# Bidirectional selective scan block followed by causal attention with routed expert projections

A Trainium2 kernel in raw Bass, and a series of changes to it. Each change is traced through the code, then its result is given.

The kernel runs eight batches as a software pipeline: `plan()` lays the work of three neighbouring batches out as pieces over 4 units of 16 steps, and every engine walks the same rows through `walk`. In each step `core` runs the state scan, with PE broadcasting a row into `bps`, ACT making `bbc` and `decay`, Pool making `binp`, and DVE scanning and reading out into `acc`. The other pieces (projections, gating, normalisation, routing, attention) share three PSUM banks, `side`, and a stage that takes a bank waits for the semaphore that `holder` names for the bank's earlier tenant. Cross-engine order comes from counting semaphores whose thresholds are mostly `done(b, per, i)`, that is `b * per + (i + 1)`. SP moves partial sums through `hyt` and `hy_d`, and the final sum for a batch is kept in `x2f` until attention adds its output to it.

## The inputs

The reference program's inputs, by name, type and shape:

~~~text
L0_attn_x: float32 [8, 1024, 256]
L0_attn_norm_g: float32 [256]
L0_attn_norm_b: float32 [256]
L0_attn_f_Win: float32 [1024, 256]
L0_attn_f_convw: float32 [512, 1, 4]
L0_attn_f_convb: float32 [512]
L0_attn_f_Wx: float32 [48, 512]
L0_attn_f_Wdt: float32 [512, 16]
L0_attn_f_bdt: float32 [512]
L0_attn_f_Alog: float32 [512, 16]
L0_attn_f_D: float32 [512]
L0_attn_f_Wout: float32 [256, 512]
L0_attn_b_Win: float32 [1024, 256]
L0_attn_b_convw: float32 [512, 1, 4]
L0_attn_b_convb: float32 [512]
L0_attn_b_Wx: float32 [48, 512]
L0_attn_b_Wdt: float32 [512, 16]
L0_attn_b_bdt: float32 [512]
L0_attn_b_Alog: float32 [512, 16]
L0_attn_b_D: float32 [512]
L0_attn_b_Wout: float32 [256, 512]
L0_ffn_sim_matrix: float32 [256, 16]
L0_ffn_gates: float32 [16]
L0_ffn_q_proj: float32 [16, 256, 64]
L0_ffn_k_proj: float32 [16, 256, 64]
L0_ffn_v_proj: float32 [16, 256, 64]
L0_ffn_o_proj: float32 [16, 64, 256]
L0_c: float32 [8, 256]
L0_wmod: float32 [256, 1536]
~~~

## The kernel

This version passes the check below. Parts that the changes do not touch are left out, as marked.

~~~python
from contextlib import ExitStack
import concourse.bass as bass
from concourse import mybir
F32 = mybir.dt.float32
ALU = mybir.AluOpType
ACT = mybir.ActivationFunctionType
AX = mybir.AxisListType.X
P = 128
B, L, D = 8, 1024, 256
DI, NS, NTAP, RANK = 512, 16, 4, 16
NE, HD = 16, 64
KD = D // P
J = DI // P
UL = 512
UT = UL // P
NT = L // P
NU = 4
STEPS = NU * NS
EC = 2
NCH = NE // EC
QW = 3 * HD
R_DT, R_B, R_C, XR = (0, 32), (32, 0), 64, 80
EPS = 1e-5
BIG = 1e30
RING = 4
SIDE = 3
PER = {
# ... lines 28 to 30 left out
def banks_of(stage, k):
# ... lines 32 to 37 left out
    return 1
def prep(db):
    o = [("x_ld", 0), ("p_st", 0), ("p_pw", 0), ("p_n", 0), ("p_h", 0), ("p_h", 1), ("p_n", 1), ("p_h", 2),
         ("p_h", 3), ("p_st2", 0), ("p_pw2", 0), ("p_base", 0), ("p_base", 1), ("p_base", 2), ("p_base", 3),
         ("p_xn", 0), ("p_T", 0), ("p_T", 1), ("p_xn", 1), ("p_T", 2), ("p_T", 3)]
    return [(a, db, 0, k) for a, k in o]
def pre(db, s):
    o = [("dg", 0), ("U", 0), ("U", 1), ("V", 0), ("dg", 1), ("U", 2), ("V", 1), ("dg", 2), ("U", 3), ("V", 2),
         ("dg", 3), ("V", 3), ("dg", 4), ("sl", 0), ("X", 0), ("C", 0), ("D", 0), ("D", 1), ("D", 2), ("D", 3),
         ("sp", 0), ("W", 0), ("ad", 0), ("dm", 0), ("W", 1), ("ad", 1), ("dm", 1), ("W", 2), ("ad", 2),
         ("dm", 2), ("W", 3), ("ad", 3), ("dm", 3)]
    return [(a, db, s, k) for a, k in o]
def gates(db, s):
    return [("Z", db, s, k) for k in range(J)] + [("zs", db, s, 0)]
def post(db, s):
    o = []
    for k in range(UT):
        o += [("bl", db, s, k), ("yT", db, s, k)]
        if k:
            o += [("yo", db, s, k - 1)]
    return o + [("yo", db, s, UT - 1)]
def ln2(db):
    o = [("l_ld", 0), ("l_st", 0), ("l_pw", 0), ("l_n", 0), ("l_h", 0), ("l_h", 1), ("l_n", 1), ("l_h", 2),
         ("l_T", 0), ("l_h", 3), ("l_T", 1), ("l_T", 2), ("l_T", 3), ("l_sq", 0), ("l_rn", 0), ("l_lg", 0),
         ("l_ge", 0), ("l_gt", 0)]
    return [(a, db, 0, k) for a, k in o]
def qkv(db, g0, g1):
    o = []
    for g in range(g0, g1):
        o += [("w_ld", db, 0, g)] + [("q", db, 0, 4 * g + i) for i in range(4)]
    return o
def attend(db, i0, i1):
    o = []
    for i in range(i0, i1):
        o += [(a, db, 0, i) for a in ("S", "E", "PT", "PV", "M", "OT", "FO")]
    return o
def mix(*lists):
    keyed = [((i + 1) / (len(x) + 1), n, i, p) for n, x in enumerate(lists) for i, p in enumerate(x)]
    return [k[3] for k in sorted(keyed, key=lambda k: k[:3])]
SLOTS = [[]] * NU
SLOTS[0] = post(-1, 3) + [("g_ld", 0, 0, 0)] + mix(gates(0, 0) + pre(0, 1), ln2(-1))
SLOTS[1] = post(0, 0) + mix(gates(0, 1) + pre(0, 2), qkv(-1, 0, 8))
SLOTS[2] = post(0, 1) + mix(gates(0, 2) + pre(0, 3), [("a_T", -1, 0, k) for k in range(4)] + attend(-1, 0, 6))
SLOTS[3] = attend(-1, 6, 8) + post(0, 2) + gates(0, 3) + prep(1) + pre(1, 0)
def spread(pieces, first):
    steps = [[] for _ in range(NS)]
    for i, p in enumerate(pieces):
        steps[first + i * (NS - first) // len(pieces)].append(p)
    return steps
def plan():
    every = [spread(x, 1) for x in SLOTS]
    flat = [p for slot in every for step in slot for p in step]
    rows = {
        "prologue": [[p for p in flat if p[1] == 1]],
        "first": [[p for p in step if p[1] >= 0] for slot in every for step in slot],
        "steady": [step for slot in every for step in slot],
        "last": [[p for p in step if p[1] <= 0] for slot in every for step in slot],
        "epilogue": [[p for p in flat if p[1] == -1]],
    }
    out, tenants = {}, [None] * SIDE
    for name, steps in rows.items():
        tenants = [t and (t[0], t[1] - 1, t[2], t[3]) for t in tenants]
        at_start, made = list(tenants), []
        turn = -sum(banks_of(p[0], p[3]) for step in steps for p in step) % SIDE
        for step in steps:
            row = []
            for p in step:
                got = []
                for _ in range(banks_of(p[0], p[3])):
                    got.append((turn % SIDE, tenants[turn % SIDE]))
                    tenants[turn % SIDE] = p
                    turn += 1
                row.append((p, got))
            made.append(row)
        if name == "steady":
            again = [t and (t[0], t[1] - 1, t[2], t[3]) for t in tenants]
            assert again == at_start, "a loop's turn must find the banks as the turn before it left them"
        out[name] = made
    return out
def done(b, per, i):
    return b * per + (i + 1)
def need(eng, sem, value):
    if isinstance(value, int) and value <= 0:
        return
    eng.wait_ge(sem, value)
def unit(s):
    back, half = s // 2, s % 2
    return back, half, (UL * half if not back else L - UL * (half + 1))
def tile_of(s, k):
    back, half, _ = unit(s)
    return NT - 1 - (UT * half + k) if back else UT * half + k
def program(nc, a, out, mod_d, hy_d):
    with ExitStack() as ctx:
        used = {}
        def sb(name, shape, dt=F32):
            n = 4
            for x in shape[1:]:
                n *= x
            used[name] = n
            return ctx.enter_context(nc.sbuf_tensor(name, shape, dt))
# ... lines 138 to 211 left out
        hT = [ctx.enter_context(nc.psum_tensor(f"hT{i}", [P, 512], F32)) for i in range(UT)]
        bps = ctx.enter_context(nc.psum_tensor("bps", [P, 512], F32))
        side = [ctx.enter_context(nc.psum_tensor(f"side{i}", [P, 512], F32)) for i in range(SIDE)]
        sems = {}
        def sem(name):
            if name not in sems:
                sems[name] = ctx.enter_context(nc.semaphore(name))
            return sems[name]
# ... lines 220 to 241 left out
                                                  sem("mixed"), sem("final"))
        s_c, s_pc, s_ac, s_vc, s_pec = (sem("consts"), sem("pool_once"), sem("act_once"), sem("dve_once"),
                                        sem("pe_once"))
        NGATE = 22
        tk_["l_lg"] = s_gate
        def wait_apart(eng, *waits):
            waits = [(sm, v if isinstance(v, int) else eng.compute_val(v)) for sm, v in waits]
            eng.wait_ge(s_c, 1)
            for sm, v in waits:
                need(eng, sm, v)
        def holder(tenant, b):
            if tenant is None:
                return s_c, 1
            st, db, s, k = tenant
            if st in ("U", "V", "W", "D", "Z", "yT", "yo"):
                k = 4 * s + k
            elif st in ("X", "C"):
                k = s
            if st == "q":
                return s_qst, done(b + db, 4 * PER[st], 4 * k + 3)
            per = NGATE if st == "l_lg" else PER[st]
            return tk_[st], done(b + db, per, k)
        PLAN = plan()
        WEIGHTS = []
        def walk(eng, stages, core, flush):
            def pieces(row, b, seg):
                for (st, db, s, k), got in row:
                    if st in stages:
                        stages[st](b + db, s, k, [side[i] for i, _ in got], [(t, b) for _, t in got], seg)
            def body(b, seg):
                for i, row in enumerate(PLAN[seg]):
                    pieces(row, b, seg)
                    core(b, i // NS, i % NS, seg)
            pieces(PLAN["prologue"][0], -1, "prologue")
            core(-1, NU - 1, NS, "prologue")
            body(0, "first")
            with eng.Fori(1, B - 1) as b:
                body(b, "steady")
            body(B - 1, "last")
            flush()
            pieces(PLAN["epilogue"][0], B, "epilogue")
        block = ctx.enter_context(nc.Block())
        @block.sync
        def _(sp):
            n = 0
            pairs = []
            for i, d in enumerate("fb"):
                pairs += [(win[i][:], a[f"win_{d}"]), (wdt[i], a[f"wdt_{d}"]), (wout[i][:], a[f"wout_{d}"]),
                          (convw[i][:], a[f"convw_{d}"]), (vecs[i][:], a[f"vecs_{d}"]),
                          (aneg[i][:], a[f"alog_{d}"])]
            pairs += [(norm[:], a["norm"]), (simraw, a["sim"]), (cT, a["cT"]), (wmod, a["wmod"]),
# ... lines 293 to 297 left out
            for i, d in enumerate("fb"):
                for r, c in ((R_DT[i], 0), (R_B[i], RANK), (R_C, RANK + NS)):
                    sp.dma_start(wx[i][:, :, r:r + NS], a[f"wx_{d}"][:, :, c:c + NS]).then_inc(s_w, 16)
                    n += 16
            WEIGHTS.append(n)
# ... lines 303 to 305 left out
            def row(b, m0, m1):
                return mod_d[bass.ds(b, 1), m0:m1, :].partition_broadcast(P).rearrange("p a m c -> p (a m) c")
            def tokens(t, b):
                return t[bass.ds(b, 1), :, :].rearrange("a (t p) c -> p (a t) c", p=P)
            def token_tile(t, b, k):
                return t[bass.ds(b, 1), k * P:(k + 1) * P, :].rearrange("a p c -> p (a c)")
            def x_ld(b, s, k, *_):
                need(sp, pe_["FO"], done(b - 2, PER["FO"], NT - 1))
                need(sp, s_base, (b) * 16)
                sp.dma_start(bufx[:], tokens(a["x"], b)).then_inc(s_x, 16)
                need(sp, s_pb, done(b - 1, 4, 3))
                sp.dma_start(modp[:], row(b, 0, 3)).then_inc(s_modp, 16)
            def p_base(b, s, k, *_):
                if k == 3:
                    need(sp, s_pb, done(b, 4, 3))
                    sp.dma_start(tokens(hy_d, b), bufx[:]).then_inc(s_base, 16)
            def g_ld(b, s, k, *_):
                need(sp, tk_["yo"], done(b - 1, PER["yo"], 15))
                sp.dma_start(ga_bc[:], row(b, 2, 3).rearrange("p m c -> p (m c)")).then_inc(s_ga, 16)
            def bl(b, s, k, *_):
                back, half, _0 = unit(s)
                waits = [(s_yadd, done(b, 16, 4 * s + k - 2))]
                if back:
                    waits += [(x, 16 * done(b, 4, 3)) for x in s_hys]
                else:
                    waits += [(s_base, (b + 1) * 16), (s_hys[k % 2], 16 * done(b, 4, 2 * s + k // 2 - 1))]
                wait_apart(sp, *waits)
                sp.dma_start(hyt[:, k % 2, :], token_tile(hy_d, b, tile_of(s, k))).then_inc(s_hyl[k % 2], 16)
            def yo(b, s, k, *_):
                if not unit(s)[0]:
                    need(sp, s_yadd, done(b, 16, 4 * s + k))
                    sp.dma_start(token_tile(hy_d, b, tile_of(s, k)), hyt[:, k % 2, :]).then_inc(s_hys[k % 2], 16)
            def l_ld(b, s, k, *_):
                sp.dma_start(modl[:], row(b, 3, 5)).then_inc(s_modl, 16)
                sp.dma_start(gb_bc[:], row(b, 5, 6).rearrange("p m c -> p (m c)")).then_inc(s_gb, 16)
            def w_ld(b, s, g, *_):
                if g >= 2:
                    need(sp, pe_["q"], done(b, 32, 4 * (g - 2) + 3))
                sp.dma_start(wq[:, g % 2], a["wqkv"][g]).then_inc(s_wq[g % 2], 16)
            def a_T(b, s, k, *_):
                if k == 0:
                    need(sp, pe_["q"], done(b, 32, 31))
                    sp.dma_start(wo[:], a["wo"]).then_inc(s_wo, 16)
            def FO(b, s, k, *_):
                need(sp, s_fadd, done(b, 8, k))
                sp.dma_start(token_tile(out, b, k), ft[:, k % 2, :]).then_inc(s_out[k % 2], 16)
            walk(sp, {"x_ld": x_ld, "p_base": p_base, "g_ld": g_ld, "bl": bl, "yo": yo, "l_ld": l_ld,
                      "w_ld": w_ld, "a_T": a_T, "FO": FO}, lambda *_: None, lambda: None)
            for q in range(2):
                sp.wait_ge(s_out[q], 16 * B * NT // 2)
                sp.wait_ge(s_hys[q], 16 * B * 4)
        @block.tensor
        def _(pe):
            def take(tenants):
                for t, b in tenants:
                    need(pe, *holder(t, b))
# ... lines 362 to 370 left out
            mm.then_inc(s_pec, 1)
            def p_T(b, s, i, bk, tn, seg):
                take(tn)
                need(pe, s_pxn, done(b, 2, i // 2))
                for k in range(KD):
                    for q in range(2):
                        mm = pe.transpose(bk[0][:, 256 * k + P * q:256 * k + P * (q + 1)],
                                          bufh[:, 2 * i + q, k * P:(k + 1) * P], ident[:])
                mm.then_inc(pe_["p_T"], 1)
            def U(b, s, j, bk, tn, seg):
                back, half, lo = unit(s)
# ... lines 382 to 404 left out
            def X(b, s, _k, bk, tn, seg):
                take(tn)
                need(pe, s_sl, done(b, 4, s))
                for j in range(J):
                    mm = pe.matmul(bk[0][0:XR, :], wx[s // 2][:, j, :], us[:, j, :], start=(j == 0), stop=(j == J - 1))
                mm.then_inc(pe_["X"], 1)
            def C(b, s, _k, bk, tn, seg):
                wait_apart(pe, holder(*tn[0]), (tk_["X"], done(b, 4, s)))
                for t in range(UT):
                    mm = pe.transpose(bk[0][:, t * NS:(t + 1) * NS], xd[R_C:R_C + NS, s % 2, t * P:(t + 1) * P],
                                      ident[R_C:R_C + NS, R_C:R_C + NS])
                mm.then_inc(pe_["C"], 1)
            def Dt(b, s, j, bk, tn, seg):
                take(tn)
                need(pe, tk_["X"], done(b, 4, s))
                r = R_DT[s // 2]
                pe.matmul(bk[0][:], wdt[s // 2][:, j * P:(j + 1) * P], xd[r:r + RANK, s % 2, :],
                          start=True, stop=True).then_inc(pe_["D"], 1)
            def Z(b, s, j, bk, tn, seg):
# ... lines 424 to 429 left out
                mm.then_inc(pe_["Z"], 1)
            def yT(b, s, k, bk, tn, seg):
                take(tn)
                need(pe, s_acc, done(b, 4 * STEPS, 4 * NS * s + 4 * NS - 1))
                for j in range(J):
                    mm = pe.transpose(bk[0][:, j * P:(j + 1) * P], acc[:, s % 2, k, j * P:(j + 1) * P], ident[:])
                mm.then_inc(pe_["yT"], 1)
            def yo(b, s, k, bk, tn, seg):
                take(tn)
                need(pe, tk_["yT"], done(b, 16, 4 * s + k))
                for j in range(J):
                    mm = pe.matmul(bk[0][:, 0:D], yg[:, k % 2, j, :], wout[s // 2][:, j, :], start=(j == 0),
                                   stop=(j == J - 1))
                mm.then_inc(pe_["yo"], 1)
            def l_T(b, s, i, bk, tn, seg):
                take(tn)
                need(pe, s_lh, done(b, 4, i))
                for k in range(KD):
                    for q in range(2):
                        mm = pe.transpose(bk[0][:, 256 * k + P * q:256 * k + P * (q + 1)],
                                          bufh[:, 2 * i + q, k * P:(k + 1) * P], ident[:])
                mm.then_inc(pe_["l_T"], 1)
            def l_lg(b, s, _k, bk, tn, seg):
                take(tn)
                need(pe, tk_["l_T"], done(b, 4, 3))
                for t in range(NT):
                    for k in range(KD):
                        mm = pe.matmul(bk[0][:, t * NE:(t + 1) * NE], h2T[:, k, t * P:(t + 1) * P], simn[:, k, :],
                                       start=(k == 0), stop=(k == KD - 1))
                mm.then_inc(pe_["l_lg"], 1)
            def q(b, s, i, bk, tn, seg):
                g, pair = i // 4, i % 4
# ... lines 462 to 469 left out
            def a_T(b, s, i, bk, tn, seg):
                wait_apart(pe, holder(*tn[0]), (s_qst, done(b, 128, 127)))
                for w in range(2):
                    for h in range(2):
                        mm = pe.transpose(bk[0][0:HD, 256 * w + P * h:256 * w + P * (h + 1)],
                                          qkvb[:, 2 * i + h, w * HD:(w + 1) * HD], ident[:])
                mm.then_inc(pe_["a_T"], 1)
            def S(b, s, i, bk, tn, seg):
                take(tn)
                need(pe, tk_["a_T"], done(b, 4, 3))
                for h in range(len(bk)):
                    w = min((i + 1) * P - 512 * h, 512)
                    mm = pe.matmul(bk[h][:, 0:w], qkT[0:HD, 0, i * P:(i + 1) * P], qkT[0:HD, 1, 512 * h:512 * h + w],
                                   start=True, stop=True)
                mm.then_inc(pe_["S"], 1)
# ... lines 485 to 490 left out
            def PV(b, s, i, bk, tn, seg):
                take(tn)
                need(pe, tk_["PT"], done(b, 8, i))
                for k in range(i + 1):
                    mm = pe.matmul(bk[0][:, 0:HD], probT[:, k, :], qkvb[:, k, 2 * HD:3 * HD], start=(k == 0),
                                   stop=(k == i))
                mm.then_inc(pe_["PV"], 1)
# ... lines 498 to 503 left out
            def FO(b, s, i, bk, tn, seg):
                take(tn)
                need(pe, tk_["OT"], done(b, 8, i))
                need(pe, s_wo, 16 * (b + 1))
                for k in range(NT):
                    mm = pe.matmul(bk[0][:, 0:D], probT[:, k, :], wo[:, k, :], start=(k == 0), stop=(k == NT - 1))
                mm.then_inc(pe_["FO"], 1)
            def turn(b, i):
                need(pe, s_scan, done(b, 4 * STEPS, 4 * i + 3))
                for t in range(UT):
# ... lines 514 to 516 left out
                    mm.then_inc(s_turn, 1)
            def core(b, s, n, seg):
                i = NS * s + n
                nxt = i + 1 if seg != "prologue" else i
                if not (seg == "last" and nxt == STEPS):
                    m, r = nxt % NS, R_B[nxt // NS % NU // 2]
                    need(pe, tk_["X"], done(b, 4, nxt // NS))
                    need(pe, s_bc, done(b, STEPS, nxt - 1))
                    pe.matmul(bps[:], ident[r:r + NS, r + m:r + m + 1].to_broadcast([NS, P]),
                              xd[r:r + NS, (nxt // NS) % 2, :], start=True, stop=True).then_inc(s_bp, 1)
                if seg != "prologue" and not (seg == "first" and i == 0):
                    turn(b, i - 1)
# ... lines 529 to 534 left out
        def _(act):
# ... lines 536 to 542 left out
            ins.then_inc(s_ac, 1)
            def p_T(b, s, i, bk, tn, seg):
                act.wait_ge(pe_["p_T"], done(b, 4, i))
                for k in range(KD):
                    ins = act.activation(xnT[:, k, 256 * i:256 * (i + 1)], bk[0][:, 256 * k:256 * (k + 1)], ACT.Identity,
                                         bias=norm[:, 1, k:k + 1], scale=norm[:, 0, k:k + 1])
                ins.then_inc(tk_["p_T"], 1)
            def U(b, s, j, bk, tn, seg):
                half = s % 2
# ... lines 552 to 556 left out
            def V(b, s, j, bk, tn, seg):
                act.wait_ge(pe_["V"], done(b, 16, 4 * s + j))
                need(act, s_dm, done(b, 16, 4 * s - 1))
                act.activation(us[:, j, :], bk[0][:], ACT.Identity, bias=vecs[s // 2][:, 0, j:j + 1])\
                   .then_inc(tk_["V"], 1)
            def sl(b, s, k, bk, tn, seg):
                act.wait_ge(tk_["V"], done(b, 16, 4 * s + 3))
                act.activation(us[:], us[:], ACT.Silu).then_inc(s_sl, 1)
            def W(b, s, j, bk, tn, seg):
                act.wait_ge(pe_["W"], done(b, 16, 4 * s + j))
                need(act, pe_["yT"], done(b, 16, 4 * s - 5))
                act.activation(acc[:, s % 2, :, j * P:(j + 1) * P], bk[0][:].rearrange("p (t d) -> p t d", t=UT),
                               ACT.Copy).then_inc(tk_["W"], 1)
            def X(b, s, k, bk, tn, seg):
                act.wait_ge(pe_["X"], done(b, 4, s))
                act.activation(xd[:, s % 2, :], bk[0][0:XR, :], ACT.Copy).then_inc(tk_["X"], 1)
            def C(b, s, k, bk, tn, seg):
                act.wait_ge(pe_["C"], done(b, 4, s))
                need(act, s_acc, done(b, 4 * STEPS, 4 * NS * (s - 1) - 1))
                act.activation(ct[:, s % 2].rearrange("p t n -> p (t n)"), bk[0][:, 0:UT * NS], ACT.Copy)\
                   .then_inc(tk_["C"], 1)
# ... lines 578 to 583 left out
            def sp_(b, s, k, bk, tn, seg):
                v = dtb[:, s % 2]
                act.wait_ge(tk_["D"], done(b, 16, 4 * s + 3))
                act.activation(v, v, ACT.Exp, scale=-1.0).then_inc(s_sp0, 1)
                act.wait_ge(s_sp0, done(b, 4, s))
                act.activation(v, v, ACT.Ln, bias=one[:, 0:1]).then_inc(s_sp1, 1)
            def Z(b, s, j, bk, tn, seg):
                act.wait_ge(pe_["Z"], done(b, 16, 4 * s + j))
                need(act, tk_["yT"], done(b, 16, 4 * s - 1))
                act.activation(sz[:, j, :], bk[0][:], ACT.Copy).then_inc(tk_["Z"], 1)
            def zs(b, s, k, bk, tn, seg):
                act.wait_ge(tk_["Z"], done(b, 16, 4 * s + 3))
                act.activation(sz[:], sz[:], ACT.Silu).then_inc(s_zs, 1)
            def l_T(b, s, i, bk, tn, seg):
                act.wait_ge(pe_["l_T"], done(b, 4, i))
                act.activation(h2T[:, :, 256 * i:256 * (i + 1)], bk[0][:].rearrange("p (k t) -> p k t", k=KD),
                               ACT.Copy).then_inc(tk_["l_T"], 1)
            def l_sq(b, s, k, bk, tn, seg):
                act.wait_ge(s_lh, done(b, 4, 3))
                act.wait_ge(s_base, 16 * (b + 2) if seg != "epilogue" else 16 * B)
                for t in range(NT):
                    ins = act.activation(junk[:, t, :], bufh[:, t, :], ACT.Square, accum_out=ve[:, 3, t:t + 1])
                ins.then_inc(s_sq, 1)
            def l_ge(b, s, k, bk, tn, seg):
                act.wait_ge(s_gate, done(b, NGATE, NGATE - 1))
                act.activation(gt[0], gt[0], ACT.Exp).then_inc(s_gexp, 1)
            def a_T(b, s, i, bk, tn, seg):
                act.wait_ge(pe_["a_T"], done(b, 4, i))
                act.activation(qkT[0:HD, :, 256 * i:256 * (i + 1)], bk[0][0:HD, :].rearrange("p (k t) -> p k t", k=2),
                               ACT.Copy).then_inc(tk_["a_T"], 1)
            def E(b, s, i, bk, tn, seg):
                act.wait_ge(tk_["S"], done(b, 8, i))
                v = prob[:, 0:(i + 1) * P]
                act.activation(v, v, ACT.Exp, bias=mxs[:, 3:4], scale=HD ** -0.5, accum_out=rsum[:, 0:1])\
                   .then_inc(s_exp, 1)
            def PT(b, s, i, bk, tn, seg):
                act.wait_ge(pe_["PT"], done(b, 8, i))
                for h in range(len(bk)):
                    w = min(i + 1 - 4 * h, 4)
                    ins = act.activation(probT[:, 4 * h:4 * h + w, :],
                                         bk[h][:, 0:w * P].rearrange("p (k t) -> p k t", k=w), ACT.Copy)
                ins.then_inc(tk_["PT"], 1)
            def OT(b, s, i, bk, tn, seg):
                act.wait_ge(pe_["OT"], done(b, 8, i))
                for h in range(2):
                    ins = act.activation(probT[:, 4 * h:4 * h + 4, :], bk[h][:].rearrange("p (k t) -> p k t", k=4),
                                         ACT.Copy)
                ins.then_inc(tk_["OT"], 1)
            def core(b, s, n, seg):
                i = NS * s + n
                nxt = i + 1 if seg != "prologue" else i
                if not (seg == "last" and nxt == STEPS):
                    act.wait_ge(s_bp, done(b, STEPS, nxt))
                    need(act, s_in, done(b, 4 * STEPS, 4 * (nxt - 2) + 3))
                    act.activation(bbc[:, nxt % 2, :], bps[:], ACT.Copy).then_inc(s_bc, 1)
                if seg == "prologue":
                    return
                if n == 0:
                    act.wait_ge(s_ad, done(b, 16, 4 * s + 3))
                for j in range(J):
                    r = 4 * i + j
                    need(act, s_scan, done(b, 4 * STEPS, r - RING))
                    act.activation(decay[:, r % RING, :], dtb[:, s % 2, j, :], ACT.Exp,
                                   scale=aneg[s // 2][:, j, n:n + 1]).then_inc(s_dec, 1)
            walk(act, {"p_T": p_T, "U": U, "V": V, "sl": sl, "W": W, "X": X, "C": C, "D": Dt, "sp": sp_, "Z": Z,
                       "zs": zs, "l_T": l_T, "l_sq": l_sq, "l_ge": l_ge, "a_T": a_T, "E": E, "PT": PT, "OT": OT},
                 core, lambda: None)
        @block.gpsimd
        def _(pool):
            for i in range(2):
                ins = pool.memset(wx[i][:], 0.0)
            ins.then_inc(s_pc, 1)
            pool.memset(ident[:], 0.0)
            pool.memset(causal[:], 0.0)
            pool.memset(zero3[:], 0.0)
            pool.memset(ones, 1.0)
            pool.memset(mhalf[:], -0.5)
            pool.memset(one[:], 1.0).then_inc(s_pc, 1)
            pool.wait_ge(s_pc, 2)
            pool.affine_select(out=ident[:], in_=ident[:], compare_op=ALU.not_equal, fill=1.0, base=0,
                               pattern=[[-1, P]], channel_multiplier=1)
            pool.affine_select(out=causal[:], in_=causal[:], compare_op=ALU.is_ge, fill=-BIG, base=0,
# ... lines 666 to 672 left out
            pool.wait_ge(s_pc, 4)
            pool.tensor_scalar(simrn, simrn, 1e12, None, ALU.min).then_inc(s_pc, 1)
            pool.wait_ge(s_pc, 5)
            pool.tensor_tensor(simn[:], simraw, simrn.unsqueeze(1).broadcast_to([P, KD, NE]), ALU.mult)\
                .then_inc(s_pc, 1)
            pool.wait_ge(s_vc, 9)
            def power(mv, w, b, s_in_, s_mid, s_end):
                wait_apart(pool, (s_in_, done(b, 1, 0)))
                pool.tensor_scalar(ve[:, w, :], mv[:, :, 1], EPS, None, ALU.add).then_inc(s_mid, 1)
                pool.wait_ge(s_mid, done(b, 1, 0))
                pool.tensor_tensor(rsx[:, w, :], ve[:, w, :], mhalf[:, 0:NT], ALU.pow).then_inc(s_end, 1)
            def p_pw(b, *_):
                power(mvx, 0, b, s_aggx, s_pwv, s_pw)
            def p_pw2(b, *_):
                power(mvh, 1, b, s_aggh, s_pw2v, s_pw2)
            def l_pw(b, *_):
                power(mvl, 2, b, s_aggl, s_pw3v, s_pw3)
            def modulate(b, i, mod, s_mid, s_end):
                v = bufh[:, 2 * i:2 * i + 2, :]
                pool.tensor_tensor(v, v, mod[:, 1:2, :].broadcast_to([P, 2, D]), ALU.mult).then_inc(s_mid, 1)
                pool.wait_ge(s_mid, done(b, 4, i))
                pool.tensor_tensor(v, v, mod[:, 0:1, :].broadcast_to([P, 2, D]), ALU.add).then_inc(s_end, 1)
            def p_h(b, s, i, *_):
                pool.wait_ge(s_pn, done(b, 2, i // 2))
                pool.wait_ge(s_modp, 16 * (b + 1))
                modulate(b, i, modp, s_ph1, s_ph)
# ... lines 699 to 718 left out
            def ad(b, s, j, *_):
                pool.wait_ge(s_sp1, done(b, 4, s))
                pool.tensor_tensor(dtb[:, s % 2, j, :], dtb[:, s % 2, j, :], dub[:, s % 2, j, :], ALU.add)\
                    .then_inc(s_ad, 1)
            def dm(b, s, j, *_):
                pool.wait_ge(s_ad, done(b, 16, 4 * s + j))
                pool.tensor_tensor(dub[:, s % 2, j, :], dtb[:, s % 2, j, :], us[:, j, :], ALU.mult).then_inc(s_dm, 1)
            def yo(b, s, k, *_):
                back = s // 2
                pool.wait_ge(tk_["yo"], done(b, 16, 4 * s + k))
                pool.wait_ge(s_hyl[k % 2], 16 * done(b, 8, 2 * s + k // 2))
                dst = x2f[:, tile_of(s, k), :] if back else hyt[:, k % 2, :]
                pool.tensor_tensor(dst, hyt[:, k % 2, :], ytmp[:], ALU.add).then_inc(s_yadd, 1)
            def l_h(b, s, i, *_):
                pool.wait_ge(s_ln, done(b, 2, i // 2))
                pool.wait_ge(s_modl, 16 * (b + 1))
                modulate(b, i, modl, s_lh1, s_lh)
            def l_rn(b, *_):
                pool.wait_ge(s_sq, done(b, 1, 0))
                pool.tensor_tensor(rsx[:, 3, :], ve[:, 3, :], mhalf[:, 0:NT], ALU.pow).then_inc(s_rn1, 1)
                wait_apart(pool, (s_rn1, done(b, 1, 0)))
                pool.tensor_scalar(rsx[:, 3, :], rsx[:, 3, :], 1e12, None, ALU.min).then_inc(s_rn, 1)
            def M(b, s, i, *_):
                pool.wait_ge(tk_["PV"], done(b, 8, i))
                pool.tensor_tensor(prob.rearrange("p (e d) -> p e d", e=NE),
                                   attn[:].unsqueeze(1).broadcast_to([P, NE, HD]),
                                   rw[:, i, :].unsqueeze(2).broadcast_to([P, NE, HD]), ALU.mult).then_inc(s_mix, 1)
            def FO(b, s, i, *_):
                pool.wait_ge(tk_["FO"], done(b, 8, i))
                pool.tensor_tensor(ft[:, i % 2, :], ft[:, i % 2, :], x2f[:, i, :], ALU.add).then_inc(s_fadd, 1)
            def core(b, s, n, seg):
                if seg == "prologue":
                    return
                i = NS * s + n
                if n == 0:
                    pool.wait_ge(s_dm, done(b, 16, 4 * s + 3))
                pool.wait_ge(s_bc, done(b, STEPS, i))
                for j in range(J):
                    r = 4 * i + j
                    need(pool, s_scan, done(b, 4 * STEPS, r - RING))
                    pool.tensor_tensor(binp[:, r % RING, :], dub[:, s % 2, j, :], bbc[:, i % 2, :], ALU.mult)\
                        .then_inc(s_in, 1)
# ... lines 761 to 763 left out
        def _(dve):
# ... lines 765 to 804 left out
            def normalise(dst, src, mv, w, i, s_end):
                for t in range(4 * i, 4 * i + 4):
                    ins = dve.tensor_scalar(dst[:, t, :], src[:, t, :], mv[:, t, 0:1], rsx[:, w, t:t + 1],
                                            ALU.subtract, ALU.mult)
                ins.then_inc(s_end, 1)
            def p_st(b, *_):
                dve.wait_ge(s_x, 16 * (b + 1))
                stats(bufx, mvx, b, s_stx, s_aggx)
            def p_n(b, s, i, *_):
                dve.wait_ge(s_pw, done(b, 1, 0))
                need(dve, pe_["p_T"], done(b - 1, 4, 3))
                normalise(bufh, bufx, mvx, 0, i, s_pn)
            def p_st2(b, *_):
                dve.wait_ge(s_ph, done(b, 4, 3))
                stats(bufh, mvh, b, s_sth, s_aggh)
            def p_xn(b, s, i, *_):
                dve.wait_ge(s_pw2, done(b, 1, 0))
                dve.wait_ge(s_pb, done(b, 4, 2 * i + 1))
                normalise(bufh, bufh, mvh, 1, i, s_pxn)
            def yT(b, s, k, bk, *_):
                back, half, lo = unit(s)
                at = (tile_of(s, k) - lo // P) * P
                dve.wait_ge(pe_["yT"], done(b, 16, 4 * s + k))
                dve.wait_ge(s_zs, done(b, 4, s))
                need(dve, pe_["yo"], done(b, 16, 4 * s + k - 2))
                y = bk[0][:].rearrange("p (j t) -> p j t", j=J)
                dve.tensor_tensor(yg[:, k % 2], y[:, :, ::-1] if back else y, sz[:, :, at:at + P], ALU.mult)\
                   .then_inc(tk_["yT"], 1)
            def yo(b, s, k, bk, *_):
                dve.wait_ge(pe_["yo"], done(b, 16, 4 * s + k))
                need(dve, s_yadd, done(b, 16, 4 * s + k - 1))
                dve.wait_ge(s_ga, 16 * (b + 1))
                dve.tensor_tensor(ytmp[:], bk[0][:, 0:D], ga_bc[:], ALU.mult).then_inc(tk_["yo"], 1)
            def l_st(b, *_):
                dve.wait_ge(s_yadd, done(b, 16, 15))
                stats(x2f, mvl, b, s_stl, s_aggl)
            def l_n(b, s, i, bk, tn, seg):
                dve.wait_ge(s_pw3, done(b, 1, 0))
                dve.wait_ge(pe_["p_T"], 4 * B if seg == "epilogue" else done(b + 1, 4, 3))
                normalise(bufh, x2f, mvl, 2, i, s_ln)
            def l_lg(b, s, _k, bk, tn, seg):
                at = [0]
                def step(ins):
                    ins.then_inc(s_gate, 1)
                    dve.wait_ge(s_gate, done(b, NGATE, at[0]))
                    at[0] += 1
                def over(v):
                    return v.unsqueeze(2).broadcast_to([P, NT, NE])
                def experts(v):
                    return v.unsqueeze(1).broadcast_to([P, NT, NE])
                G, LG, ON, K, S1, S2 = gt
                m0, m1, m2 = small[:, 0, :], small[:, 1, :], small[:, 2, :]
                dve.wait_ge(pe_["l_lg"], done(b, 1, 0))
                dve.wait_ge(s_rn, done(b, 1, 0))
                dve.wait_ge(s_base, 16 * B if seg == "epilogue" else 16 * (b + 2))
                step(dve.tensor_tensor(LG, bk[0][:, 0:NT * NE].rearrange("p (t e) -> p t e", t=NT),
                                       over(rsx[:, 3, :]), ALU.mult))
# ... lines 862 to 891 left out
            def q(b, s, i, bk, *_):
                g, pair = i // 4, i % 4
                dve.wait_ge(pe_["q"], done(b, 32, i))
                if i == 0:
                    dve.wait_ge(pe_["l_T"], done(b, 4, 3))
                    dve.wait_ge(s_sq, done(b, 1, 0))
                for e in range(EC):
                    for h in range(2):
                        t, ex = 2 * pair + h, EC * g + e
                        v, src, w = qkvb[:, t, :], bk[h][:, e * QW:(e + 1) * QW], rw[:, t, ex:ex + 1]
                        if ex == 0:
                            ins = dve.tensor_scalar(v, src, w, None, ALU.mult)
                        else:
                            dve.wait_ge(s_qst, done(b, 128, 4 * i + 2 * e + h - 2 if e else 4 * (i - 4) + 2 + h))
                            ins = dve.scalar_tensor_tensor(v, src, w, v, ALU.mult, ALU.add)
                        ins.then_inc(s_qst, 1)
            def S(b, s, i, bk, tn, seg):
                dve.wait_ge(pe_["S"], done(b, 8, i))
                if i:
                    dve.wait_ge(pe_["OT"], done(b, 8, i - 1))
                if i == 0:
                    dve.wait_ge(s_gate2, done(b, 4, 3))
                for h in range(len(bk)):
                    w = min(i * P - 512 * h, 512)
                    if w > 0:
                        dve.tensor_copy(prob[:, 512 * h:512 * h + w], bk[h][:, 0:w])
                o = (i * P) % 512
                dve.tensor_tensor(prob[:, i * P:(i + 1) * P], bk[-1][:, o:o + P], causal[:], ALU.add).then_inc(s_s, 1)
                dve.wait_ge(s_s, done(b, 16, 2 * i))
                dve.tensor_reduce(mxs[:, 2:3], prob[:, 0:(i + 1) * P], AX, ALU.max).then_inc(s_s, 1)
                dve.wait_ge(s_s, done(b, 16, 2 * i + 1))
                if i:
                    dve.wait_ge(s_exp, done(b, 8, i - 1))
                dve.tensor_scalar(mxs[:, 3:4], mxs[:, 2:3], -(HD ** -0.5), None, ALU.mult).then_inc(tk_["S"], 1)
            def PV(b, s, i, bk, tn, seg):
                dve.wait_ge(s_exp, done(b, 8, i))
                dve.reciprocal(rsum[:, 1:2], rsum[:, 0:1]).then_inc(s_ri, 1)
                dve.wait_ge(s_ri, done(b, 8, i))
                dve.wait_ge(pe_["PV"], done(b, 8, i))
                if i:
                    dve.wait_ge(s_mix, done(b, 8, i - 1))
                dve.tensor_scalar(attn[:], bk[0][:, 0:HD], rsum[:, 1:2], None, ALU.mult).then_inc(tk_["PV"], 1)
            def FO(b, s, i, bk, tn, seg):
                dve.wait_ge(pe_["FO"], done(b, 8, i))
                if i < 2:
                    dve.wait_ge(s_pb, 4 * B if seg == "epilogue" else done(b + 1, 4, 3))
                if i >= 2 or seg == "epilogue":
                    dve.wait_ge(s_out[i % 2], 16 * done(b, 4, i // 2 - 1))
                dve.wait_ge(s_gb, 16 * (b + 1))
                dve.tensor_tensor(ft[:, i % 2, :], bk[0][:, 0:D], gb_bc[:], ALU.mult).then_inc(tk_["FO"], 1)
            def read_out(b, i, t):
                s, n = i // NS if i >= 0 else NU - 1, i % NS
                dve.wait_ge(s_turn, done(b, 4 * STEPS, 4 * i + t))
                if n == 0:
                    dve.wait_ge(tk_["W"], done(b, 16, 4 * (i // NS) + 3))
                    dve.wait_ge(tk_["C"], done(b, 4, i // NS))
                need(dve, s_acc, done(b, 4 * STEPS, 4 * (i - 1) + t))
                dve.scalar_tensor_tensor(acc[:, s % 2, t, :], hT[t][:], ct[:, s % 2, t, n:n + 1], acc[:, s % 2, t, :],
                                         ALU.mult, ALU.add).then_inc(s_acc, 1)
            def core(b, s, n, seg):
                if seg == "prologue":
                    return
                i, half = NS * s + n, s % 2
                for j in range(J):
                    r = 4 * i + j
                    dve.wait_ge(s_dec, done(b, 4 * STEPS, r))
                    dve.wait_ge(s_in, done(b, 4 * STEPS, r))
                    if j == 0:
                        need(dve, s_turn, done(b, 4 * STEPS, 4 * (i - 2) + 3))
                        if half:
                            dve.wait_ge(s_car, done(b, 2 * NS, NS * (s // 2) + n))
                    first = carry[:, j, n:n + 1] if half else 0.0
                    dve.tensor_tensor_scan(hst[:, i % 2, j, :], decay[:, r % RING, :], binp[:, r % RING, :], first,
                                           ALU.mult, ALU.add).then_inc(s_scan, 1)
                    if not (seg == "first" and i == 0):
                        read_out(b, i - 1, j)
                if not half:
                    dve.wait_ge(s_scan, done(b, 4 * STEPS, 4 * i + 3))
                    dve.tensor_copy(carry[:, :, n], hst[:, i % 2, :, UL - 1]).then_inc(s_car, 1)
            walk(dve, {"p_st": p_st, "p_n": p_n, "p_st2": p_st2, "p_xn": p_xn, "yT": yT, "yo": yo, "l_st": l_st,
                       "l_n": l_n, "l_lg": l_lg, "l_gt": l_gt, "q": q, "S": S, "PV": PV, "FO": FO},
                 core, lambda: [read_out(B - 1, STEPS - 1, t) for t in range(UT)])
def kernel(**inputs):
# ... lines 975 to 978 left out
    def blocks(w):
        return w.reshape(-1, P, w.shape[-1]).transpose(1, 0, 2)
# ... lines 981 to 1001 left out
    aps = {k: nc.dram_tensor(f"in_{k}", v.shape, F32, kind="ExternalInput").ap() for k, v in arr.items()}
    out = nc.dram_tensor("out", (B, L, D), F32, kind="ExternalOutput").ap()
    mod_d = nc.dram_tensor("mod_scratch", (B, 6, D), F32).ap()
    hy_d = nc.dram_tensor("partial_scratch", (B, L, D), F32).ap()
# ... lines 1006 to 1009 left out
~~~

## The check

Each version is built for the chip and then run in the instruction-level simulator with its race detector on. The run must end, and the outputs must be finite and agree with the reference within bounds. A version can fail by a data race (a PSUM bank conflict among them), a semaphore race, a deadlock, NaN or inf, wrong values, a read of memory that it has not written, or a refusal by the build. The simulator fills memory that was never written with NaN and refuses most reads of bytes that still belong to an earlier tile.

## Change 1, to the kernel above

~~~diff
--- before.py
+++ after.py
@@ -78,7 +78,7 @@
 SLOTS[0] = post(-1, 3) + [("g_ld", 0, 0, 0)] + mix(gates(0, 0) + pre(0, 1), ln2(-1))
 SLOTS[1] = post(0, 0) + mix(gates(0, 1) + pre(0, 2), qkv(-1, 0, 8))
 SLOTS[2] = post(0, 1) + mix(gates(0, 2) + pre(0, 3), [("a_T", -1, 0, k) for k in range(4)] + attend(-1, 0, 6))
-SLOTS[3] = attend(-1, 6, 8) + post(0, 2) + gates(0, 3) + prep(1) + pre(1, 0)
+SLOTS[3] = post(0, 2) + mix(gates(0, 3), attend(-1, 6, 8)) + prep(1) + pre(1, 0)
 def spread(pieces, first):
     steps = [[] for _ in range(NS)]
     for i, p in enumerate(pieces):
~~~

The change moves the last two attention tiles in `SLOTS[3]` from before `post(0, 2)` to after it, interleaved with `gates(0, 3)`. Two things are to be checked: whether the `side` banks still pass between tenants without a circular wait, and whether `FO` reads tiles 6 and 7 of `x2f` before `yo` of the next batch writes them.

Every engine walks one `PLAN`, and the change only reorders pieces inside `SLOTS[3]`. `mix` keeps each list's own order, so `S` to `FO` still follow one another. ACT's `Z` for unit 3 waits for `tk_["yT"]` at `done(b, 16, 11)`, the last `yT` of `post(0, 2)`, which stands earlier. `x_ld` waits for `pe_["FO"]` of tile 7, still ahead of `prep(1)`. Bank waits point backward in the common order, so no circle forms.

Pool's `yo` writes `x2f[:, tile_of(s, k), :]` when `back` is set. For unit 2, `tile_of` is 7 - k, so `post(0, 2)` writes tiles 7, 6, 5 and 4 of batch b. Pool's `FO` for batch b-1 reads `x2f[:, i, :]` with i = 6 and 7 and now comes after all four. The Trainium skill, "TensorE: Matmul & The Clock Gate", states that GPSIMD is strict FIFO per Q7 core, and both instructions use the same partitions.

Nothing makes `yo` wait for that `FO`. From turn b = 1 on, tiles 6 and 7 of batch b-1 receive batch b's sums, so finite but wrong values are stored for batches 0 to 6.

Verdict: it gives wrong values.

Result: the version gave wrong values.

~~~text
output 0 (8, 1024, 256): relative error 5.780e-01 (under 2e-2 is asked for); farthest at (0, 785, 188): 5458.39697265625 for 111.30757141113281
~~~

## Change 2, to the kernel above

~~~diff
--- before.py
+++ after.py
@@ -324,12 +324,16 @@
                 sp.dma_start(ga_bc[:], row(b, 2, 3).rearrange("p m c -> p (m c)")).then_inc(s_ga, 16)
             def bl(b, s, k, *_):
                 back, half, _0 = unit(s)
-                waits = [(s_yadd, done(b, 16, 4 * s + k - 2))]
+                last = 16 * done(b, 4, 2 * s + k // 2 - 1)
+                if not isinstance(last, int):
+                    last = sp.compute_val(last)
+                need(sp, s_yadd, done(b, 16, 4 * s + k - 2))
                 if back:
-                    waits += [(x, 16 * done(b, 4, 3)) for x in s_hys]
+                    for q in range(2):
+                        need(sp, s_hys[q], 16 * done(b, 4, 3))
                 else:
-                    waits += [(s_base, (b + 1) * 16), (s_hys[k % 2], 16 * done(b, 4, 2 * s + k // 2 - 1))]
-                wait_apart(sp, *waits)
+                    need(sp, s_base, (b + 1) * 16)
+                    need(sp, s_hys[k % 2], last)
                 sp.dma_start(hyt[:, k % 2, :], token_tile(hy_d, b, tile_of(s, k))).then_inc(s_hyl[k % 2], 16)
             def yo(b, s, k, *_):
                 if not unit(s)[0]:
~~~

The change replaces `wait_apart` in `bl` with separate `need` calls, only the `s_hys` threshold `last` being computed ahead. Two things are to be checked: whether the value computed into `last` is still intact and correct when the wait on `s_hys[k % 2]` uses it, and whether the load into `hyt` still follows every earlier access to that half and every store to `hy_d` it reads.

In forward units `last` is 16(4b + 2s + k // 2): the half `k % 2` has had four stores in each earlier batch and 2s + k // 2 in this one, 16 each. Inside the loop `sp.compute_val(last)` makes it a value before the other `need` calls lower their own expressions. The removed `wait_apart` kept its first computed value across two more `compute_val` calls and a wait, so such a value outlives both. No line reassigns `last`, and backward units do not use it. The wait gets the right number.

Pool's `yo` two pieces earlier used the same half, and `s_yadd` at `done(b, 16, 4 * s + k - 2)` counts it. For s = 0, k = 0 that is 16b - 1, piece 14 of the previous batch, also half 0; in batch 0 it is negative and `need` returns. The earlier store out of the half is covered by `last`, or in backward units by 64(b + 1).

Forward loads read the `p_base` store, covered by `s_base` at 16(b + 1). Backward loads read forward stores, and both `s_hys` at 64(b + 1) cover all eight. The dropped `s_c` wait concerns constants, which this transfer does not touch.

Verdict: it passes the check.

Result: the version passed the check.

## Change 3, to the kernel above

~~~diff
--- before.py
+++ after.py
@@ -907,8 +907,7 @@
                         ins.then_inc(s_qst, 1)
             def S(b, s, i, bk, tn, seg):
                 dve.wait_ge(pe_["S"], done(b, 8, i))
-                if i:
-                    dve.wait_ge(pe_["OT"], done(b, 8, i - 1))
+                need(dve, pe_["OT"], done(b, 8, i - 1))
                 if i == 0:
                     dve.wait_ge(s_gate2, done(b, 4, 3))
                 for h in range(len(bk)):
@@ -920,8 +919,7 @@
                 dve.wait_ge(s_s, done(b, 16, 2 * i))
                 dve.tensor_reduce(mxs[:, 2:3], prob[:, 0:(i + 1) * P], AX, ALU.max).then_inc(s_s, 1)
                 dve.wait_ge(s_s, done(b, 16, 2 * i + 1))
-                if i:
-                    dve.wait_ge(s_exp, done(b, 8, i - 1))
+                need(dve, s_exp, done(b, 8, i - 1))
                 dve.tensor_scalar(mxs[:, 3:4], mxs[:, 2:3], -(HD ** -0.5), None, ALU.mult).then_inc(tk_["S"], 1)
             def PV(b, s, i, bk, tn, seg):
                 dve.wait_ge(s_exp, done(b, 8, i))
~~~

The change makes the vector engine's `S` wait on `pe_["OT"]` and `s_exp` through `need` for every tile, the first of a batch included. Two things are to be checked: whether the thresholds for tile 0 count exactly the previous batch's completions, with zero in the loop's first turn, and whether those completions never depend on the `S` that waits for them.

For tile 0 both calls use `done(b, 8, -1)`, which is 8b. `E` adds one to `s_exp` per tile, and ACT's `OT` waits for `pe_["OT"]` at `done(b, 8, i)`, so that semaphore too rises by eight a batch. After batch b-1 each stands at 8b. The attention pieces first run in turn b = 1 for batch 0, where the threshold is zero; in the epilogue it is the integer 56, seven batches' worth. For later tiles the thresholds are the same 8b + i that the guarded waits used.

Tile 7 of batch b-1 lies in `SLOTS[3]` of one turn, and `S` for tile 0 of batch b in `SLOTS[2]` of the next. Before DVE arrives there, its own `PV` for that tile 7 has waited for `s_exp` at 8b. Its own `FO` has waited for `pe_["FO"]` at 8b; PE's `FO` waited for `tk_["OT"]` at 8b, and ACT adds to that only after waiting for `pe_["OT"]` at 8b.

Both added waits are therefore already met when DVE issues them, and no completion they name can depend on the new `S`.

Verdict: it passes the check.

Result: the version passed the check.

## Change 4, to the kernel above

~~~diff
--- before.py
+++ after.py
@@ -66,6 +66,8 @@
     for g in range(g0, g1):
         o += [("w_ld", db, 0, g)] + [("q", db, 0, 4 * g + i) for i in range(4)]
     return o
+def turn_qk(db):
+    return [("a_T", db, 0, k) for k in range(4)]
 def attend(db, i0, i1):
     o = []
     for i in range(i0, i1):
@@ -632,19 +634,18 @@
             def core(b, s, n, seg):
                 i = NS * s + n
                 nxt = i + 1 if seg != "prologue" else i
+                if seg != "prologue":
+                    if n == 0:
+                        act.wait_ge(s_ad, done(b, 16, 4 * s + 3))
+                    for j in range(J):
+                        r = 4 * i + j
+                        need(act, s_scan, done(b, 4 * STEPS, r - RING))
+                        act.activation(decay[:, r % RING, :], dtb[:, s % 2, j, :], ACT.Exp,
+                                       scale=aneg[s // 2][:, j, n:n + 1]).then_inc(s_dec, 1)
                 if not (seg == "last" and nxt == STEPS):
                     act.wait_ge(s_bp, done(b, STEPS, nxt))
                     need(act, s_in, done(b, 4 * STEPS, 4 * (nxt - 2) + 3))
                     act.activation(bbc[:, nxt % 2, :], bps[:], ACT.Copy).then_inc(s_bc, 1)
-                if seg == "prologue":
-                    return
-                if n == 0:
-                    act.wait_ge(s_ad, done(b, 16, 4 * s + 3))
-                for j in range(J):
-                    r = 4 * i + j
-                    need(act, s_scan, done(b, 4 * STEPS, r - RING))
-                    act.activation(decay[:, r % RING, :], dtb[:, s % 2, j, :], ACT.Exp,
-                                   scale=aneg[s // 2][:, j, n:n + 1]).then_inc(s_dec, 1)
             walk(act, {"p_T": p_T, "U": U, "V": V, "sl": sl, "W": W, "X": X, "C": C, "D": Dt, "sp": sp_, "Z": Z,
                        "zs": zs, "l_T": l_T, "l_sq": l_sq, "l_ge": l_ge, "a_T": a_T, "E": E, "PT": PT, "OT": OT},
                  core, lambda: None)
~~~

The change makes the scalar engine's `core` issue the `decay` activations before the `bbc` copy, and adds an unused helper `turn_qk`. Two things are to be checked: whether the `s_scan` and `s_ad` waits can be met before that step's `s_bc` increment, and whether the later copy still reads `bps` and overwrites `bbc` in step with the tensor engine and Pool.

At step i the decay `r = 4 * i + j` waits for `s_scan` at r - 4, the scan of step i-1. That scan needs `s_dec` of step i-1, issued in ACT's previous `core`, and `s_in` of step i-1. Pool's product there needs `s_bc` for step i-1, which ACT copied in the `core` of step i-2. DVE's `read_out` of step i-2, which runs between those scans, needs a turn from PE's `core` of step i-1, and PE first waits for the same copy. At `n == 0`, `s_ad` comes from Pool pieces of the slot before, which stand before Pool's `core` of step i-1. None of these needs the copy for step i+1 that now follows.

The copy keeps its own conditions. PE writes `bps` for `nxt` once `s_bc` has counted the copy of `nxt - 1`, and ACT reads it after `s_bp` counts `nxt`. `bbc[:, nxt % 2, :]` last served step i-1, and `s_in` at `4 * (nxt - 2) + 3` counts all four products of that step. Pool waits for `s_bc` before using the new half. The prologue skips the decays and makes the first copy. `turn_qk` is called nowhere.

Verdict: it passes the check.

Result: the version passed the check.

## Change 5, on top of change 3

~~~diff
--- before.py
+++ after.py
@@ -78,7 +78,7 @@
 SLOTS[0] = post(-1, 3) + [("g_ld", 0, 0, 0)] + mix(gates(0, 0) + pre(0, 1), ln2(-1))
 SLOTS[1] = post(0, 0) + mix(gates(0, 1) + pre(0, 2), qkv(-1, 0, 8))
 SLOTS[2] = post(0, 1) + mix(gates(0, 2) + pre(0, 3), [("a_T", -1, 0, k) for k in range(4)] + attend(-1, 0, 6))
-SLOTS[3] = attend(-1, 6, 8) + post(0, 2) + gates(0, 3) + prep(1) + pre(1, 0)
+SLOTS[3] = post(0, 2) + mix(gates(0, 3), attend(-1, 6, 8)) + prep(1) + pre(1, 0)
 def spread(pieces, first):
     steps = [[] for _ in range(NS)]
     for i, p in enumerate(pieces):
@@ -907,7 +907,8 @@
                         ins.then_inc(s_qst, 1)
             def S(b, s, i, bk, tn, seg):
                 dve.wait_ge(pe_["S"], done(b, 8, i))
-                need(dve, pe_["OT"], done(b, 8, i - 1))
+                if i:
+                    dve.wait_ge(pe_["OT"], done(b, 8, i - 1))
                 if i == 0:
                     dve.wait_ge(s_gate2, done(b, 4, 3))
                 for h in range(len(bk)):
~~~

The change restores the `if i` guard on the `pe_["OT"]` wait in `S`, and places the last two attention tiles after `post(0, 2)`, mixed with `gates(0, 3)`. Two things are to be checked: whether `x2f` still holds the earlier batch's tiles 6 and 7 when `FO` reads them, and whether `S` for tile 0 overwrites `prob` only after the previous batch's `OT` has read it.

`SLOTS[3]` now opens with `post(0, 2)`. Its four `yo` pieces run on Pool with `back` set, and `dst` is `x2f[:, tile_of(s, k), :]`; for unit 2, `tile_of` gives 7, 6, 5 and 4, all for batch b. Pool's `FO` for tiles 6 and 7 of batch b-1 comes later on the same queue and adds `x2f[:, i, :]`. `yo` waits for `tk_["yo"]` and `s_hyl` only, and neither counts an attention piece. In turn b = 1 tile 7 and then tile 6 of `x2f` are replaced by batch 1's sums before batch 0's `FO` reads them. Both instructions sit on one engine in that order; the addition takes the wrong operand.

`prob` for tile 0 has no direct wait on `pe_["OT"]` again. DVE still waits for `pe_["S"]` at 8b + 1, and PE issues that `S` after `OT` of the previous batch. The Trainium skill, "TensorE: Matmul & The Clock Gate", states that matmuls start and complete in program order, so `OT` has read `prob`.

`x2f` alone decides: tiles 6 and 7 of batches 0 to 6 are stored with the next batch's sums.

Verdict: it gives wrong values.

Result: the version gave wrong values.

~~~text
output 0 (8, 1024, 256): relative error 5.780e-01 (under 2e-2 is asked for); farthest at (0, 785, 188): 5458.39697265625 for 111.30752563476562
~~~

## Change 6, to the kernel above

~~~diff
--- before.py
+++ after.py
@@ -336,10 +336,14 @@
                     need(sp, s_yadd, done(b, 16, 4 * s + k))
                     sp.dma_start(token_tile(hy_d, b, tile_of(s, k)), hyt[:, k % 2, :]).then_inc(s_hys[k % 2], 16)
             def l_ld(b, s, k, *_):
+                need(sp, s_lh, done(b - 1, 4, 3))
                 sp.dma_start(modl[:], row(b, 3, 5)).then_inc(s_modl, 16)
+                need(sp, tk_["FO"], done(b - 1, 8, 7))
                 sp.dma_start(gb_bc[:], row(b, 5, 6).rearrange("p m c -> p (m c)")).then_inc(s_gb, 16)
             def w_ld(b, s, g, *_):
-                if g >= 2:
+                if g < 2:
+                    need(sp, pe_["FO"], done(b - 1, 8, 7))
+                else:
                     need(sp, pe_["q"], done(b, 32, 4 * (g - 2) + 3))
                 sp.dma_start(wq[:, g % 2], a["wqkv"][g]).then_inc(s_wq[g % 2], 16)
             def a_T(b, s, k, *_):
~~~

The change adds waits on `s_lh` and `tk_["FO"]` before the two loads in `l_ld`, and on `pe_["FO"]` before the first two loads in `w_ld`. Two things are to be checked: whether the thresholds name the previous batch's last completions and are zero in the loop's first turn, and whether nothing they wait for needs a transfer queued later on the sync engine.

`l_ld` and `w_ld` receive the attention's batch, b. `done(b - 1, 4, 3)` is 4b, and four `l_h` pieces a batch each add one to `s_lh`. `done(b - 1, 8, 7)` is 8b; DVE's `FO` adds one to `tk_["FO"]` per tile and PE's `FO` one to `pe_["FO"]`, eight tiles a batch. Each threshold is thus the previous batch's last count. In turn b = 1 the batch is 0, and the values are -4 + 4 and -8 + 8, both zero.

Before SP reaches batch b's `l_ld` in `SLOTS[0]`, it has issued the store of tile 7 of batch b-1 from `SLOTS[3]` of the turn before. That store waited for `s_fadd` at 8b. Pool adds to `s_fadd` only after `tk_["FO"]`, and DVE to `tk_["FO"]` only after `pe_["FO"]`, so both stand at 8b.

`s_lh` lies further back: DVE's `q` 0 of batch b-1 waited for all four `pe_["l_T"]`, and PE's `l_T` waits for `s_lh` tile by tile. All added waits are met on arrival, so none depends on a transfer that SP has still to issue.

Verdict: it passes the check.

Result: the version passed the check.

## Change 7, on top of change 4

~~~diff
--- before.py
+++ after.py
@@ -73,21 +73,35 @@
     for i in range(i0, i1):
         o += [(a, db, 0, i) for a in ("S", "E", "PT", "PV", "M", "OT", "FO")]
     return o
+COST = {
+    "U": 1.8, "V": 3.5, "W": 2.2, "X": 4.7, "C": 0.6, "D": 1.0, "Z": 1.8, "yT": 0.6, "yo": 2.3, "p_T": 0.6,
+    "l_T": 0.6, "l_lg": 2.0, "q": 3.1, "a_T": 0.6, "S": 2.0, "PT": 0.9, "PV": 1.0, "OT": 1.2, "FO": 3.6,
+}
+def cost(piece):
+    return COST.get(piece[0], 0.4)
 def mix(*lists):
-    keyed = [((i + 1) / (len(x) + 1), n, i, p) for n, x in enumerate(lists) for i, p in enumerate(x)]
+    keyed = []
+    for n, pieces in enumerate(lists):
+        total, sofar = sum(map(cost, pieces)), 0.0
+        for i, p in enumerate(pieces):
+            keyed.append(((sofar + cost(p) / 2) / total, n, i, p))
+            sofar += cost(p)
     return [k[3] for k in sorted(keyed, key=lambda k: k[:3])]
-SLOTS = [[]] * NU
-SLOTS[0] = post(-1, 3) + [("g_ld", 0, 0, 0)] + mix(gates(0, 0) + pre(0, 1), ln2(-1))
-SLOTS[1] = post(0, 0) + mix(gates(0, 1) + pre(0, 2), qkv(-1, 0, 8))
-SLOTS[2] = post(0, 1) + mix(gates(0, 2) + pre(0, 3), [("a_T", -1, 0, k) for k in range(4)] + attend(-1, 0, 6))
-SLOTS[3] = attend(-1, 6, 8) + post(0, 2) + gates(0, 3) + prep(1) + pre(1, 0)
-def spread(pieces, first):
+SLOTS = [
+    post(-1, 3) + [("g_ld", 0, 0, 0)] + mix(gates(0, 0) + pre(0, 1), ln2(-1) + qkv(-1, 0, 2)),
+    post(0, 0) + mix(gates(0, 1) + pre(0, 2), qkv(-1, 2, 7)),
+    post(0, 1) + mix(gates(0, 2) + pre(0, 3), qkv(-1, 7, 8) + turn_qk(-1) + attend(-1, 0, 6)),
+    attend(-1, 6, 8) + post(0, 2) + gates(0, 3) + prep(1) + pre(1, 0),
+]
+def spread(pieces):
     steps = [[] for _ in range(NS)]
-    for i, p in enumerate(pieces):
-        steps[first + i * (NS - first) // len(pieces)].append(p)
+    total, sofar = sum(map(cost, pieces)), 0.0
+    for p in pieces:
+        steps[min(int((sofar + cost(p) / 2) / total * NS), NS - 1)].append(p)
+        sofar += cost(p)
     return steps
 def plan():
-    every = [spread(x, 1) for x in SLOTS]
+    every = [spread(x) for x in SLOTS]
     flat = [p for slot in every for step in slot for p in step]
     rows = {
         "prologue": [[p for p in flat if p[1] == 1]],
@@ -272,8 +286,8 @@
                         stages[st](b + db, s, k, [side[i] for i, _ in got], [(t, b) for _, t in got], seg)
             def body(b, seg):
                 for i, row in enumerate(PLAN[seg]):
+                    core(b, i // NS, i % NS, seg)
                     pieces(row, b, seg)
-                    core(b, i // NS, i % NS, seg)
             pieces(PLAN["prologue"][0], -1, "prologue")
             core(-1, NU - 1, NS, "prologue")
             body(0, "first")
~~~

The change places pieces by estimated cost, starts them at step 0, spreads `qkv` over three slots, and runs `core` before each step's pieces. Two things are to be checked: whether the next unit's `X` always precedes the last step's `core` that waits for it, and whether `q` reads `rw` only after `l_gt` has finished writing it.

PE's `core` at step 15 of a slot waits for `tk_["X"]` of the next unit and now precedes that step's pieces. By `COST`, the rest of `pre` behind `X` weighs 17.0, with half of `X` 19.35. The slots total 101.7, 130.1, 138.3 and 94.3, so one step holds at most 8.65. More than two steps' weight follows the middle of `X`, which puts it at step 13 or earlier in every slot. `post` pieces at step 0 fit too: `yT` needs the read-out and turn that the same step's `core` performs first.

In `SLOTS[0]` the midpoint of `l_gt` is 38.1 of 101.7, step 5, and that of `q` 0 is 42.45, step 6. Between them DVE runs `core` of step 6 in unit 0, where `half` is 0, and it waits for `s_scan` at 256b + 28, for scans issued after `l_gt`. The Trainium skill, "PSUM — Partial Sum Buffer", calls VectorE's queue strict FIFO, so `rw` is complete. In the epilogue `ln2(-1)` is followed directly by `qkv` from group 0, the identical DVE sequence of the version it starts from.

Verdict: it passes the check.

Result: the version passed the check.
